# A change to a kernel

A Trainium2 kernel in Tile for eight cores. Each change is traced through the code before it is run; then its result is given, and at the end why.

## The inputs

From the reference program:

~~~python
kernel_name = 'mk_decoder_postln_d1_seqx_r4_22f595'
~~~

The reference program's inputs, by name, type and shape, before any split over the cores:

~~~text
x: bfloat16 [8, 256, 256]
ctx_768: bfloat16 [8, 77, 192]
L0_attn_W_qkv: bfloat16 [256, 768]
L0_attn_W_out: bfloat16 [256, 256]
L0_xattn_Wq: bfloat16 [256, 256]
L0_xattn_bq: bfloat16 [256]
L0_xattn_Wk: bfloat16 [192, 256]
L0_xattn_bk: bfloat16 [256]
L0_xattn_Wv: bfloat16 [192, 256]
L0_xattn_bv: bfloat16 [256]
L0_ffn_expert_sel: bfloat16 [32, 256]
L0_ffn_keys: bfloat16 [32, 256, 128]
L0_ffn_values: bfloat16 [32, 128, 256]
~~~

## The kernel

This version passes the check below.

~~~python
import concourse.bass as bass
import concourse.tile as tile
from concourse import mybir
from concourse.libnrt import PhysicalAddress, get_dma_mask_from_physical, logical_to_physical_core_id
BF = mybir.dt.bfloat16
F32 = mybir.dt.float32
I32 = mybir.dt.int32
AF = mybir.ActivationFunctionType
OP = mybir.AluOpType
AX = mybir.AxisListType
ET = mybir.EngineType
CORES = ("core_a", "core_b", "hbm")
NEG = -1e30
EPS = 1e-5
def input_shard_spec():
    return {"x": (CORES, None, None), "ctx_768": (CORES, None, None)}
def kernel(tc, ins, outs):
    nc = tc.nc
    PE, V, S, G = nc.tensor, nc.vector, nc.scalar, nc.gpsimd
    with (
        tc.sbuf_pool(name="const", bufs=1) as const,
        tc.sbuf_pool(name="work", bufs=3) as work,
        tc.sbuf_pool(name="small", bufs=6) as small,
        tc.psum_pool(name="big", bufs=4) as big,
        tc.psum_pool(name="misc", bufs=2) as misc,
        tc.psum_pool(name="accp", bufs=2) as accp,
        tc.tile_pool(name="dram", bufs=1, space=bass.MemoryType.DRAM) as dram,
    ):
        x_sb = const.tile([128, 2, 256], BF, name="x_sb")
        nc.sync.dma_start(out=x_sb[:], in_=ins["x"][0].rearrange("(t p) d -> p t d", p=128))
        wq_in = ins["L0_attn_W_qkv"].rearrange("(c p) n -> p c n", p=128)
        wqkv = []
        for i in range(3):
            wqkv.append(const.tile([128, 2, 256], BF, name=f"wqkv{i}"))
        nc.scalar.dma_start(out=wqkv[1][:], in_=wq_in[:, :, 256:512])
        nc.sync.dma_start(out=wqkv[0][:], in_=wq_in[:, :, 0:256])
        nc.sync.dma_start(out=wqkv[2][:], in_=wq_in[:, :, 512:768])
        wout = const.tile([128, 2, 256], BF, name="wout")
        nc.sync.dma_start(out=wout[:], in_=ins["L0_attn_W_out"].rearrange("(c p) n -> p c n", p=128))
        ctx = const.tile([77, 192], BF, name="ctx")
        nc.sync.dma_start(out=ctx[:], in_=ins["ctx_768"][0])
        xwq = const.tile([128, 2, 256], BF, name="xwq")
        nc.sync.dma_start(out=xwq[:], in_=ins["L0_xattn_Wq"].rearrange("(c p) n -> p c n", p=128))
        xwk = const.tile([96, 2, 256], BF, name="xwk")
        nc.sync.dma_start(out=xwk[:], in_=ins["L0_xattn_Wk"].rearrange("(c p) n -> p c n", p=96))
        xwv = const.tile([97, 2, 256], BF, name="xwv")
        nc.sync.dma_start(out=xwv[0:96], in_=ins["L0_xattn_Wv"].rearrange("(c p) n -> p c n", p=96))
        nc.sync.dma_start(out=xwv[96:97, 0, :], in_=ins["L0_xattn_bv"].rearrange("(o n) -> o n", o=1))
        bk = const.tile([128, 2], BF, name="bk")
        nc.sync.dma_start(out=bk[:], in_=ins["L0_xattn_bk"].rearrange("(c p) -> p c", p=128))
        bq = const.tile([128, 2], BF, name="bq")
        nc.sync.dma_start(out=bq[:], in_=ins["L0_xattn_bq"].rearrange("(c p) -> p c", p=128))
        sel = const.tile([32, 256], BF, name="sel")
        nc.sync.dma_start(out=sel[:], in_=ins["L0_ffn_expert_sel"][:, :])
        keys = []
        vals = []
        for q in range(4):
            kt = const.tile([128, 8, 2, 128], BF, name=f"keys{q}")
            nc.sync.dma_start(out=kt[:], in_=ins["L0_ffn_keys"][8 * q:8 * q + 8].rearrange("e (p c) f -> p e c f", c=2))
            keys.append(kt)
        for q in range(4):
            vt = const.tile([128, 8, 256], BF, name=f"vals{q}")
            nc.sync.dma_start(out=vt[:], in_=ins["L0_ffn_values"][8 * q:8 * q + 8].rearrange("e f v -> f e v"))
            vals.append(vt)
        S.preload_act_table_set("natural_log_exp_and_others")
        warm = const.tile([128, 512], BF, name="warm")
        V.memset(warm[:], 0.0)
        ident = const.tile([128, 128], BF, name="ident")
        G.memset(ident[:], 0.0)
        G.affine_select(out=ident[:], in_=ident[:], pattern=[[-1, 128]], compare_op=OP.not_equal, fill=1.0, base=0, channel_multiplier=1)
        pidx = const.tile([128, 1], I32, name="pidx")
        G.iota(pidx[:], pattern=[[0, 1]], base=0, channel_multiplier=1)
        mask1 = const.tile([128, 128], BF, name="mask1")
        G.memset(mask1[:], 0.0)
        for h in range(2):
            m = mask1[64 * h:64 * h + 64, :]
            G.affine_select(out=m, in_=m, pattern=[[1, 128]], compare_op=OP.is_gt, fill=NEG, base=0, channel_multiplier=-1)
            G.affine_select(out=m, in_=m, pattern=[[-1, 128]], compare_op=OP.is_ge, fill=NEG, base=64, channel_multiplier=1)
        mask0 = const.tile([128, 128], BF, name="mask0")
        G.tensor_copy(mask0[:], mask1[:])
        G.memset(mask0[:, 0:64], NEG)
        nsel = const.tile([128, 4], BF, name="nsel")
        G.memset(nsel[:], 0.0)
        for g in range(4):
            n = nsel[32 * g:32 * g + 32]
            G.affine_select(out=n, in_=n, pattern=[[-1, 4]], compare_op=OP.not_equal, fill=-1.0, base=0, channel_multiplier=1)
        cen = const.tile([128, 2, 256], BF, name="cen")
        G.memset(cen[:], -1.0 / 256)
        for k in range(2):
            G.affine_select(out=cen[:, k, :], in_=cen[:, k, :], pattern=[[-1, 256]], compare_op=OP.not_equal, fill=255.0 / 256, base=128 * k, channel_multiplier=1)
        gath = const.tile([128, 2, 7, 256], BF, name="gath")
        G.memset(gath[:], 0.0)
        mbufs = {}
        for t in range(2):
            for pr in range(2):
                mb = const.tile([128, 4, 32], BF, name=f"mbuf{t}{pr}")
                V.memset(mb[:], 0.0)
                mbufs[t, pr] = mb
        pbit = const.tile([128, 1], I32, name="pbit")
        hm = const.tile([128, 2], F32, name="hm")
        eps = const.tile([128, 1], F32, name="eps")
        V.memset(eps[:], EPS)
        gates_t = []
        for t in range(2):
            gt = const.tile([128, 36], F32, name=f"gates{t}")
            for i in range(4):
                G.memset(gt[:, 32 + i:33 + i], 2.0 + i)
            gates_t.append(gt)
        xT = const.tile([128, 2, 320], BF, name="xT")
        V.memset(xT[:, :, 0:64], 0.0)
        qT, qz, kz, kT = [], [], [], []
        for t in range(2):
            qT.append(const.tile([128, 2, 128], BF, name=f"qT{t}"))
            qz.append(const.tile([128, 2, 2, 128], BF, name=f"qz{t}"))
            kz.append(const.tile([128, 2, 2, 192], BF, name=f"kz{t}"))
            kT.append(const.tile([128, 2, 192], BF, name=f"kT{t}"))
        V.memset(kz[0][:, :, :, 0:64], 0.0)
        V.memset(kT[0][:, :, 0:64], 0.0)
        V4 = const.tile([128, 4, 16, 17], BF, name="V4")
        V.memset(V4[:, :, :, 16:17], 1.0)
        cT = const.tile([97, 2, 77], BF, name="cT")
        V.memset(cT[96:97, :, :], 1.0)
        with tc.manual_schedule(engines={ET.PE, ET.DVE, ET.Activation, ET.Pool}):
            def warmup(n):
                w = big.tile([128, 256], F32, name="ps_b")
                for _ in range(n):
                    PE.matmul(w[:], lhsT=warm[:, 0:128], rhs=warm[:, 0:256], start=True, stop=True)
            def dummy(ap, n, start=False):
                for _ in range(n):
                    PE.matmul(ap, lhsT=warm[:, 0:128], rhs=warm[:, 0:256], start=start, stop=False, skip_group_check=True)
            V.tensor_single_scalar(out=pbit[:], in_=pidx[:], scalar=16, op=OP.bitwise_and)
            V.tensor_scalar(out=hm[:, 0:1], in0=pbit[:], scalar1=-1.0 / 16, scalar2=1.0, op0=OP.mult, op1=OP.add)
            V.tensor_scalar(out=hm[:, 1:2], in0=pbit[:], scalar1=1.0 / 16, scalar2=None, op0=OP.mult)
            warmup(9)
            px = [misc.tile([128, 2, 128], BF, name="ps_m") for c in range(2)]
            for c in range(2):
                for t in range(2):
                    PE.transpose(px[c][:, t, :], x_sb[:, t, 128 * c:128 * c + 128], ident[:])
            V.tensor_copy(xT[:, 0, 64:320], px[0][:].rearrange("p t n -> p (t n)"))
            S.activation(xT[:, 1, 64:320], px[1][:].rearrange("p t n -> p (t n)"), AF.Copy)
            warmup(2)
            psk = []
            for m in range(2):
                pk = big.tile([128, 256], F32, name="ps_b")
                for c in range(2):
                    PE.matmul(pk[:], lhsT=wqkv[1][:, c, 128 * m:128 * m + 128], rhs=xT[:, c, 64:320], start=c == 0, stop=c == 1)
                psk.append(pk)
            psq = misc.tile([128, 2, 256], F32, name="ps_m")
            for m in range(2):
                for c in range(2):
                    PE.matmul(psq[:, m, :], lhsT=wqkv[0][:, c, 128 * m:128 * m + 128], rhs=xT[:, c, 64:320], start=c == 0, stop=c == 1)
            wo = const.tile([128, 2, 256], BF, name="wo")
            def center_wout():
                wsum = small.tile([128, 2], F32, name="wsum")
                junk = work.tile([128, 256], BF, name="junkw")
                for k in range(2):
                    S.activation(junk[:], wout[:, k, :], AF.Copy, scale=1.0 / 256, accum_out=wsum[:, k:k + 1])
                return wsum
            def center_wout2(wsum):
                for k in range(2):
                    G.tensor_scalar(out=wo[:, k, :], in0=wout[:, k, :], scalar1=wsum[:, k:k + 1], scalar2=None, op0=OP.subtract)
            def ts(j):
                return (slice(0, 128), slice(64, 192)) if j == 0 else (slice(64, 256), slice(0, 192))
            def q_evac(j):
                S.activation(qT[j][:], psq[:, :, 128 * j:128 * j + 128], AF.Copy)
            def kz_evac(j):
                t, s = ts(j)
                n = t.stop - t.start
                for c in range(2):
                    V.tensor_tensor(out=kz[j][:, c, :, s], in0=psk[c][:, t].unsqueeze(1).broadcast_to([128, 2, n]), in1=hm[:].unsqueeze(2).broadcast_to([128, 2, n]), op=OP.mult)
            def kT_evac(j):
                t, s = ts(j)
                for c in range(2):
                    S.activation(kT[j][:, c, s], psk[c][:, t], AF.Copy)
            def qz_evac(j):
                for hp in range(2):
                    G.tensor_scalar(out=qz[j][:, :, hp, :], in0=qT[j][:], scalar1=hm[:, hp:hp + 1], scalar2=None, op0=OP.mult)
            def v_mm(w):
                psv = accp.tile([128, 2, 256], F32, name="acc")
                for bb in range(2):
                    b = 2 * w + bb
                    for c in range(2):
                        PE.matmul(psv[:, bb, :], lhsT=xT[:, c, 64 * b:64 * b + 128], rhs=wqkv[2][:, c, :], start=c == 0, stop=c == 1)
                return psv
            def v_evac(w, psv):
                src = psv[:].rearrange("p b (h d) -> p b h d", d=16)
                for bb in range(2):
                    S.activation(V4[:, 2 * w + bb, :, 0:16], src[:, bb], AF.Copy)
            def s_stage(j, pr):
                gs = (pr, pr + 2)
                ps = {g: big.tile([128, 4, 128], F32, name="ps_b") for g in gs}
                for par in range(2):
                    msk = mask0 if j == 0 and par == 0 else mask1
                    for g in gs:
                        r = slice(64 * (g // 2), 64 * (g // 2) + 64)
                        PE.matmul(ps[g][64 * par:64 * par + 64], lhsT=ident[r, r], rhs=msk[r].unsqueeze(1).broadcast_to([64, 4, 128]), start=True, stop=False, skip_group_check=True)
                for c in range(2):
                    for par in range(2):
                        for g in gs:
                            r = slice(32 * g, 32 * g + 32)
                            qs = 64 * par
                            PE.matmul(ps[g][64 * par:64 * par + 64, 2 * c:2 * c + 2, :], lhsT=qT[j][r, c, qs:qs + 64], rhs=kz[j][r, c, :, qs:qs + 128], start=False, stop=True, skip_group_check=True)
                return ps
            def max_stage(j, ps, g):
                V.reduce_max(out=mbufs[j, g % 2][:, g, 0:4], in_=ps[g][:], axis=AX.X)
            def tr_pe(j, pr, n=0):
                pm = misc.tile([128, 128], BF, name="ps_m")
                for _ in range(n):
                    PE.transpose(pm[:], warm[:, 0:128], ident[:])
                PE.transpose(pm[:], mbufs[j, pr][:].rearrange("p g i -> p (g i)"), ident[:])
                return pm
            def tr_evac(pm):
                mT = work.tile([128, 128], BF, name="mT")
                V.tensor_copy(mT[:], pm[:])
                return mT
            def t_pre(j, pr):
                gs = (pr, pr + 2)
                ps = {g: big.tile([128, 4, 2, 64], F32, name="ps_b") for g in gs}
                for par in range(2):
                    msk = mask0 if j == 0 and par == 0 else mask1
                    for g in gs:
                        r = slice(64 * (g // 2), 64 * (g // 2) + 64)
                        PE.matmul(ps[g][:, :, par, :], lhsT=msk[r, :], rhs=ident[r, r].unsqueeze(1).broadcast_to([64, 4, 64]), start=par == 0, stop=False, skip_group_check=True)
                for c in range(2):
                    for par in range(2):
                        for g in gs:
                            r = slice(32 * g, 32 * g + 32)
                            qs = 64 * par
                            PE.matmul(ps[g][:, 2 * c:2 * c + 2, par, :], lhsT=kT[j][r, c, qs:qs + 128], rhs=qz[j][r, c, :, qs:qs + 64], start=False, stop=False, skip_group_check=True)
                return ps
            def t_m(ps, pr, mT):
                gs = (pr, pr + 2)
                for i in range(4):
                    for g in gs:
                        r = slice(32 * g, 32 * g + 32)
                        PE.matmul(ps[g][:, i, :, :].rearrange("p a q -> p (a q)"), lhsT=nsel[r, i:i + 1].broadcast_to([32, 128]), rhs=mT[r, :], start=False, stop=True, skip_group_check=True)
            def exp_stage(ps, g):
                p = work.tile([128, 4, 2, 64], BF, name="p", bufs=4)
                S.activation(p[:], ps[g][:], AF.Exp, scale=0.25)
                return p
            def av_stage(j, po, g, p):
                for i in range(4):
                    h = 8 * (i // 2) + 2 * g + i % 2
                    for par in range(2):
                        PE.matmul(po[64 * par:64 * par + 64, h, :], lhsT=p[:, i, par, :], rhs=V4[:, 2 * j + par, h, :], start=True, stop=True)
            def xset1():
                pcs = accp.tile([128, 4, 78], BF, name="acc")
                for c in range(2):
                    PE.transpose(pcs[0:96, c, 0:77], ctx[:, 96 * c:96 * c + 96], ident[0:77, 0:77])
                for c in range(2):
                    PE.transpose(pcs[:, 2 + c, 0:32], sel[:, c::2], ident[0:32, 0:32])
                S.activation(cT[0:96], pcs[0:96, 0:2, 0:77], AF.Copy)
                selT = const.tile([128, 2, 32], BF, name="selT")
                S.activation(selT[:], pcs[:, 2:4, 0:32], AF.Copy, scale=-1.0)
                pw = accp.tile([128, 2, 2, 128], BF, name="acc")
                for hc in range(2):
                    for dc in range(2):
                        PE.transpose(pw[:, hc, dc, :], xwq[:, dc, 128 * hc:128 * hc + 128], ident[:])
                wqT = const.tile([128, 2, 256], BF, name="wqT")
                S.activation(wqT[:], pw[:].rearrange("p h d n -> p h (d n)"), AF.Copy)
                return wqT, selT
            def xset2k():
                pk = accp.tile([128, 2, 77], F32, name="acc")
                for m in range(2):
                    for c in range(2):
                        PE.matmul(pk[:, m, :], lhsT=xwk[:, c, 128 * m:128 * m + 128], rhs=cT[0:96, c, :], start=c == 0, stop=c == 1)
                return pk
            def xset2k_evac(pk):
                kcT = const.tile([128, 2, 77], BF, name="kcT")
                for m in range(2):
                    V.tensor_scalar(out=kcT[:, m, :], in0=pk[:, m, :], scalar1=bk[:, m:m + 1], scalar2=None, op0=OP.add)
                return kcT
            def xset2v():
                pv = accp.tile([77, 256], F32, name="acc")
                PE.matmul(pv[:], lhsT=cT[0:97, 0, :], rhs=xwv[0:97, 0, :], start=True, stop=False)
                PE.matmul(pv[:], lhsT=cT[0:96, 1, :], rhs=xwv[0:96, 1, :], start=False, stop=True)
                junk = work.tile([77, 256], BF, name="junkv")
                vsum = small.tile([77, 1], F32, name="vsum")
                S.activation(junk[:], pv[:], AF.Copy, accum_out=vsum[:])
                vmean = small.tile([77, 1], F32, name="vmean")
                S.activation(vmean[:], vsum[:], AF.Copy, scale=-1.0 / 256)
                vc = const.tile([77, 256], BF, name="vc")
                S.activation(vc[:], pv[:], AF.Identity, bias=vmean[:])
                return vc
            def xset3(wqT, kcT):
                pa = misc.tile([128, 3, 77], F32, name="ps_m")
                for c in range(2):
                    for hc in range(2):
                        PE.matmul(pa[:, c, :], lhsT=wqT[:, hc, c::2], rhs=kcT[:, hc, :], start=hc == 0, stop=hc == 1)
                for hc in range(2):
                    PE.matmul(pa[:, 2, :], lhsT=bq[:, hc:hc + 1].broadcast_to([128, 128]), rhs=kcT[:, hc, :], start=hc == 0, stop=hc == 1)
                A = const.tile([128, 2, 77], BF, name="A")
                S.activation(A[:], pa[:, 0:2, :], AF.Copy, scale=1.0 / 16)
                c0 = const.tile([128, 77], F32, name="c0")
                S.activation(c0[:], pa[:, 2, :], AF.Copy, scale=1.0 / 16)
                return A, c0
            class Tok:
                pass
            def norm_stage(j, po):
                rd = small.tile([128, 16], F32, name="rd")
                V.reciprocal(rd[:].unsqueeze(2), po[:, :, 16:17])
                o = work.tile([128, 256], BF, name="o")
                V.tensor_tensor(out=o[:].rearrange("p (h d) -> p h d", d=16), in0=po[:, :, 0:16], in1=rd[:].unsqueeze(2).broadcast_to([128, 16, 16]), op=OP.mult)
                return o
            def proj_stage(j, o):
                pt = misc.tile([128, 2, 128], BF, name="ps_m")
                for c in range(2):
                    PE.transpose(pt[:, c, :], o[:, 128 * c:128 * c + 128], ident[:])
                oT = work.tile([128, 2, 128], BF, name="oT")
                V.tensor_copy(oT[:], pt[:])
                return oT
            def resid_mm(j):
                k_ = Tok()
                acc = accp.tile([128, 512], F32, name="acc")
                k_.T = acc[:, 0:256].rearrange("p (c n) -> p c n", c=2)
                k_.tok = acc[:, 256:512]
                xs = slice(64 + 128 * j, 192 + 128 * j)
                for k in range(2):
                    PE.matmul(k_.tok, lhsT=xT[:, k, xs], rhs=cen[:, k, :], start=k == 0, stop=False, skip_group_check=True)
                for c in range(2):
                    for k in range(2):
                        PE.matmul(k_.T[:, c, :], lhsT=cen[:, k, c::2], rhs=xT[:, k, xs], start=False, stop=False, skip_group_check=True)
                return k_
            def proj_mm(j, k_, oT):
                for k in range(2):
                    PE.matmul(k_.tok, lhsT=oT[:, k, :], rhs=wo[:, k, :], start=False, stop=False, skip_group_check=True)
                for c in range(2):
                    for k in range(2):
                        PE.matmul(k_.T[:, c, :], lhsT=wo[:, k, c::2], rhs=oT[:, k, :], start=False, stop=False, skip_group_check=True)
            def stat1(k_, mid=lambda: None):
                junk = work.tile([128, 256], BF, name="junk")
                ss = small.tile([128, 1], F32, name="ss")
                S.activation(junk[:], k_.tok, AF.Square, accum_out=ss[:])
                k_.r1T = work.tile([128, 2, 128], BF, name="r1T")
                S.activation(k_.r1T[:], k_.T, AF.Copy)
                lnv = small.tile([128, 1], F32, name="lnv")
                S.activation(lnv[:], ss[:], AF.Ln, scale=1.0 / 256, bias=eps[:])
                k_.mid = mid()
                k_.rs1 = small.tile([128, 1], F32, name="rs1")
                S.activation(k_.rs1[:], lnv[:], AF.Exp, scale=-0.5)
                k_.sg1 = small.tile([128, 1], F32, name="sg1")
                S.activation(k_.sg1[:], lnv[:], AF.Exp, scale=0.5)
                k_.e2 = small.tile([128, 1], F32, name="e2")
                k_.ss1 = ss
            def score_pe(k_, n=0):
                ps = misc.tile([128, 256], F32, name="ps_m")
                dummy(ps[:], n, True)
                ps = ps[:, 0:77]
                for c in range(2):
                    PE.matmul(ps, lhsT=k_.r1T[:, c, :], rhs=A[:, c, :], start=c == 0, stop=c == 1)
                return ps
            def score_soft(k_, ps):
                s = work.tile([128, 77], F32, name="s2")
                V.scalar_tensor_tensor(out=s[:], in0=ps, scalar=k_.rs1[:], in1=c0[:], op0=OP.mult, op1=OP.add)
                nm = small.tile([128, 1], F32, name="nm")
                V.reduce_max(out=nm[:], in_=s[:], axis=AX.X, negate=True)
                return s, nm
            def score_exp(s, nm):
                p = work.tile([128, 77], BF, name="p2")
                den = small.tile([128, 1], F32, name="den")
                S.activation(p[:], s[:], AF.Exp, bias=nm[:], accum_out=den[:])
                return p, den
            def score_norm(k_, p, den):
                rd = small.tile([128, 1], F32, name="rd2")
                V.reciprocal(rd[:], den[:])
                pn = work.tile([128, 77], BF, name="pn")
                V.tensor_scalar(out=pn[:], in0=p[:], scalar1=rd[:], scalar2=k_.sg1[:], op0=OP.mult, op1=OP.mult)
                V.tensor_scalar(out=k_.e2[:], in0=k_.ss1[:], scalar1=EPS / 256, scalar2=EPS * EPS, op0=OP.mult, op1=OP.add)
                return pn
            def xav_stage(k_, pn, n=0):
                pt = misc.tile([77, 128], BF, name="ps_m")
                for _ in range(n):
                    PE.transpose(pt[:], warm[:, 0:77], ident[:])
                PE.transpose(pt[:], pn[:], ident[:])
                pts = work.tile([77, 128], BF, name="pts2")
                V.tensor_copy(pts[:], pt[:])
                for c in range(2):
                    PE.matmul(k_.T[:, c, :], lhsT=vc[:, c::2], rhs=pts[:], start=False, stop=True, skip_group_check=True)
                k_.r2T = work.tile([128, 2, 128], BF, name="r2T")
                V.tensor_copy(k_.r2T[:], k_.T)
                k_.pts = pts
            def tok_mm(k_):
                PE.matmul(k_.tok, lhsT=k_.pts[:], rhs=vc[:], start=False, stop=False, skip_group_check=True)
            def stat2(k_):
                junk = work.tile([128, 256], BF, name="junk")
                ss = small.tile([128, 1], F32, name="ss")
                S.activation(junk[:], k_.tok, AF.Square, accum_out=ss[:])
                lnv = small.tile([128, 1], F32, name="lnv")
                S.activation(lnv[:], ss[:], AF.Ln, scale=1.0 / 256, bias=k_.e2[:])
                k_.rs2 = small.tile([128, 1], F32, name="rs2")
                S.activation(k_.rs2[:], lnv[:], AF.Exp, scale=-0.5)
                k_.ss2 = ss
            def eps3(k_):
                k_.e3 = small.tile([128, 1], F32, name="e3")
                V.scalar_tensor_tensor(out=k_.e3[:], in0=k_.ss2[:], scalar=1.0 / 256, in1=k_.e2[:], op0=OP.mult, op1=OP.add)
                V.tensor_scalar(out=k_.e3[:], in0=k_.e3[:], scalar1=EPS, scalar2=None, op0=OP.mult)
            def router_bank(n):
                ps = misc.tile([128, 256], F32, name="ps_m")
                dummy(ps[:], n, True)
                return ps
            def router_pe(k_, ps):
                for c in range(2):
                    PE.matmul(ps[:, 0:32], lhsT=k_.r2T[:, c, :], rhs=selT[:, c, :], start=c == 0, stop=c == 1)
            def router_stage(t, k_, ps):
                ez = small.tile([128, 32], F32, name="ez")
                S.activation(ez[:], ps[:, 0:32], AF.Exp, scale=k_.rs2[:])
                return ez
            def gates1(t, ez):
                ez1 = small.tile([128, 32], F32, name="ez1")
                V.tensor_scalar_add(ez1[:], ez[:], 1.0)
                gt = gates_t[t]
                V.reciprocal(gt[:, 0:32], ez1[:])
                top = small.tile([128, 8], F32, name="top")
                V.max(top[:], gt[:])
                return gt, top
            def gates2(gt, top):
                rep = small.tile([128, 36], F32, name="rep")
                V.match_replace(out=rep[:], in_to_replace=top[:], in_values=gt[:], imm_value=0.0)
                gf = work.tile([128, 32], BF, name="gf")
                V.tensor_tensor(out=gf[:], in0=gt[:, 0:32], in1=rep[:, 0:32], op=OP.subtract)
                return gf
            def gate_stage(t, gf):
                pt = misc.tile([32, 128], BF, name="ps_m")
                PE.transpose(pt[:], gf[:], ident[:])
                gT = work.tile([32, 128], BF, name="gT")
                V.tensor_copy(gT[:], pt[:])
                gd = dram.tile([32, 128], BF, name=f"gd{t}")
                nc.sync.dma_start(out=gd[:], in_=gT[:])
                gb = const.tile([128, 32, 128], BF, name=f"gb{t}")
                for a, b in ((0, 8), (8, 16), (16, 32)):
                    nc.sync.dma_start(out=gb[:, a:b], in_=gd[a:b, :].unsqueeze(0).broadcast_to([128, b - a, 128]))
                return gb
            def ffn1(t, k_, q):
                ph = big.tile([128, 4, 128], F32, name="ps_b")
                for i in range(4):
                    e = 4 * q + i
                    for c in range(2):
                        PE.matmul(ph[:, i, :], lhsT=keys[e // 8][:, e % 8, c, :], rhs=k_.r2T[:, c, :], start=c == 0, stop=c == 1)
                return ph
            def relu(t, q, ph, dve=False):
                h = const.tile([128, 4, 128], BF, name=f"h{t}{q}")
                if dve:
                    V.tensor_scalar_max(h[:], ph[:], 0.0)
                else:
                    S.activation(h[:], ph[:], AF.Relu)
                return h
            def gate_mul(h, gbs, q):
                hT = work.tile([128, 4, 128], BF, name="hT", bufs=5)
                V.tensor_tensor(out=hT[:], in0=h[:], in1=gbs[:, 4 * q:4 * q + 4, :], op=OP.mult)
                return hT
            def ffn2(k_, hT, q):
                for i in range(4):
                    e = 4 * q + i
                    PE.matmul(k_.tok, lhsT=hT[:, i, :], rhs=vals[e // 8][:, e % 8, :], start=False, stop=e == 31, skip_group_check=True)
            def final_stage(k_):
                k_.mv = mv = small.tile([128, 2], F32, name="mv")
                st = small.tile([128, 6], F32, name="st")
                V.bn_stats(st[:], k_.tok)
                V.bn_aggr(mv[:], st[:])
                lnv = small.tile([128, 1], F32, name="lnv")
                S.activation(lnv[:], mv[:, 1:2], AF.Ln, bias=k_.e3[:])
                k_.rs = small.tile([128, 1], F32, name="rs")
                S.activation(k_.rs[:], lnv[:], AF.Exp, scale=-0.5)
            def final_apply(k_):
                y = work.tile([128, 256], BF, name="y")
                V.tensor_scalar(out=y[:], in0=k_.tok, scalar1=k_.mv[:, 0:1], scalar2=k_.rs[:], op0=OP.subtract, op1=OP.mult)
                return y
            wsum = center_wout()
            kz_evac(0)
            q_evac(0)
            qz_evac(0)
            center_wout2(wsum)
            pv0 = v_mm(0)
            kz_evac(1)
            q_evac(1)
            kT_evac(0)
            kT_evac(1)
            s00 = s_stage(0, 0)
            max_stage(0, s00, 0)
            max_stage(0, s00, 2)
            pv1 = v_mm(1)
            v_evac(0, pv0)
            v_evac(1, pv1)
            s01 = s_stage(0, 1)
            qz_evac(1)
            wqT, selT = xset1()
            m00 = tr_pe(0, 0)
            max_stage(0, s01, 1)
            m00 = tr_evac(m00)
            max_stage(0, s01, 3)
            t00 = t_pre(0, 0)
            t_m(t00, 0, m00)
            p0 = exp_stage(t00, 0)
            p2 = exp_stage(t00, 2)
            pk = xset2k()
            m01 = tr_evac(tr_pe(0, 1, 2))
            kcT = xset2k_evac(pk)
            vc = xset2v()
            s10 = s_stage(1, 0)
            max_stage(1, s10, 0)
            max_stage(1, s10, 2)
            t01 = t_pre(0, 1)
            t_m(t01, 1, m01)
            p1 = exp_stage(t01, 1)
            p3 = exp_stage(t01, 3)
            A, c0 = xset3(wqT, kcT)
            po0 = accp.tile([128, 16, 17], F32, name="acc")
            av_stage(0, po0, 0, p0)
            m10 = tr_evac(tr_pe(1, 0))
            s11 = s_stage(1, 1)
            av_stage(0, po0, 2, p2)
            av_stage(0, po0, 1, p1)
            av_stage(0, po0, 3, p3)
            max_stage(1, s11, 1)
            o0 = norm_stage(0, po0)
            t10 = t_pre(1, 0)
            t_m(t10, 0, m10)
            oT0 = proj_stage(0, o0)
            p0 = exp_stage(t10, 0)
            p2 = exp_stage(t10, 2)
            k0 = resid_mm(0)
            max_stage(1, s11, 3)
            proj_mm(0, k0, oT0)
            stat1(k0)
            m11 = tr_evac(tr_pe(1, 1))
            t11 = t_pre(1, 1)
            ps = score_pe(k0)
            pden = score_soft(k0, ps)
            t_m(t11, 1, m11)
            p1 = exp_stage(t11, 1)
            pden = score_exp(*pden)
            p3 = exp_stage(t11, 3)
            po1 = accp.tile([128, 16, 17], F32, name="acc")
            av_stage(1, po1, 0, p0)
            av_stage(1, po1, 2, p2)
            av_stage(1, po1, 1, p1)
            pn0 = score_norm(k0, *pden)
            xav_stage(k0, pn0, 8)
            av_stage(1, po1, 3, p3)
            rp = router_bank(2)
            ph = [ffn1(0, k0, 0)]
            o1 = norm_stage(1, po1)
            tok_mm(k0)
            oT1 = proj_stage(1, o1)
            router_pe(k0, rp)
            h0 = [relu(0, 0, ph[0])]
            k1 = resid_mm(1)
            proj_mm(1, k1, oT1)
            stat2(k0)
            ph.append(ffn1(0, k0, 1))
            eps3(k0)
            stat1(k1, lambda: router_stage(0, k0, rp))
            ez0 = k1.mid
            gf0 = gates2(*gates1(0, ez0))
            ph.append(ffn1(0, k0, 2))
            h0.append(relu(0, 1, ph[1]))
            ps = score_pe(k1)
            ph.append(ffn1(0, k0, 3))
            pden = score_exp(*score_soft(k1, ps))
            gb0 = gate_stage(0, gf0)
            h0.append(relu(0, 2, ph[2]))
            h0.append(relu(0, 3, ph[3]))
            ph.append(ffn1(0, k0, 4))
            pn1 = score_norm(k1, *pden)
            ph.append(ffn1(0, k0, 5))
            h0.append(relu(0, 4, ph[4]))
            h0.append(relu(0, 5, ph[5]))
            xav_stage(k1, pn1)
            ph.append(ffn1(0, k0, 6))
            ph.append(ffn1(0, k0, 7))
            h0.append(relu(0, 6, ph[6]))
            ph.append(ffn1(1, k1, 0))
            rp = router_bank(0)
            router_pe(k1, rp)
            tok_mm(k1)
            h0.append(relu(0, 7, ph[7], True))
            stat2(k1)
            eps3(k1)
            ez1 = router_stage(1, k1, rp)
            h1 = [relu(1, 0, ph[8])]
            gf1 = gates2(*gates1(1, ez1))
            for q in range(1, 8):
                ph.append(ffn1(1, k1, q))
                h1.append(relu(1, q, ph[8 + q], q in (3, 5)))
                if q == 4:
                    gb1 = gate_stage(1, gf1)
            hts = [gate_mul(h0[q], gb0, q) for q in range(4)]
            for q in range(8):
                if q + 4 < 8:
                    hts.append(gate_mul(h0[q + 4], gb0, q + 4))
                else:
                    hts.append(gate_mul(h1[q - 4], gb1, q - 4))
                ffn2(k0, hts[q], q)
            final_stage(k0)
            for q in range(8):
                if q + 4 < 8:
                    hts.append(gate_mul(h1[q + 4], gb1, q + 4))
                if q == 2:
                    y0 = final_apply(k0)
                ffn2(k1, hts[8 + q], q)
            final_stage(k1)
            y1 = final_apply(k1)
        ys = (y0, y1)
        with tc.collective(replica_groups=[list(range(8))], shared_outs=[gath[:]], sems=2) as cc:
            for t in range(2):
                for arm in tc.SwitchCoreId([ET.Pool], n=128):
                    rank = arm.logical % 8
                    cores = [logical_to_physical_core_id(arm.logical - rank + r, arm.node_id_4) for r in range(8)]
                    root = PhysicalAddress.from_phys(cores[0], node_id=arm.node_id_4)
                    if rank == 0:
                        total = sum(bin(get_dma_mask_from_physical(cores[r], cores[0])).count("1") for r in range(1, 8))
                        if t == 0:
                            cc.wait_entry_barrier(synchronizes=[])
                        cc.wait_inc(cc.sems[t], total, acquire=[gath[:, t]])
                    else:
                        cc.remote_dma(
                            gath[:, t, rank - 1, :], ys[t][:], remote_sem=cc.sems[t], pid=root.pnc, routing_id=arm.pa.rid,
                            dma_engine_mask=get_dma_mask_from_physical(cores[rank], cores[0]),
                        )
        for t in range(2):
            tok = slice(128 * t, 128 * t + 128)
            nc.scalar.dma_start(out=outs[0][0, tok, :], in_=ys[t][:])
            nc.sync.dma_start(out=outs[0][1:8, tok, :].rearrange("r p d -> p r d"), in_=gath[:, t])
~~~

## The check

Each version is built for the chip and then run in the instruction-level simulator with its race detector on. The run must end, and the outputs must be finite and agree with the reference within bounds. A version can fail by a data race, a semaphore race, a deadlock, NaN or inf, wrong values, a read of memory that it has not written, or a refusal by the build. The simulator fills memory that was never written with NaN and refuses most reads of bytes that still belong to an earlier tile. Tile gives a tile its slot at its first write; tiles of one tag take their slots in the order in which the code first writes them, while other ready work may be reordered; a deadlock over slots is found when the kernel is built.

## Change 1, to the kernel above

~~~diff
--- before.py
+++ after.py
@@ -367,18 +367,21 @@
                 V.tensor_scalar(out=pn[:], in0=p[:], scalar1=rd[:], scalar2=k_.sg1[:], op0=OP.mult, op1=OP.mult)
                 V.tensor_scalar(out=k_.e2[:], in0=k_.ss1[:], scalar1=EPS / 256, scalar2=EPS * EPS, op0=OP.mult, op1=OP.add)
                 return pn
-            def xav_stage(k_, pn, n=0):
+            def xav_stage(k_, pn, n=0, fill=lambda: None, after=lambda: None):
                 pt = misc.tile([77, 128], BF, name="ps_m")
                 for _ in range(n):
                     PE.transpose(pt[:], warm[:, 0:77], ident[:])
                 PE.transpose(pt[:], pn[:], ident[:])
                 pts = work.tile([77, 128], BF, name="pts2")
                 V.tensor_copy(pts[:], pt[:])
+                fill()
                 for c in range(2):
                     PE.matmul(k_.T[:, c, :], lhsT=vc[:, c::2], rhs=pts[:], start=False, stop=True, skip_group_check=True)
                 k_.r2T = work.tile([128, 2, 128], BF, name="r2T")
+                res = after()
                 V.tensor_copy(k_.r2T[:], k_.T)
                 k_.pts = pts
+                return res
             def tok_mm(k_):
                 PE.matmul(k_.tok, lhsT=k_.pts[:], rhs=vc[:], start=False, stop=False, skip_group_check=True)
             def stat2(k_):
@@ -405,9 +408,10 @@
                 ez = small.tile([128, 32], F32, name="ez")
                 S.activation(ez[:], ps[:, 0:32], AF.Exp, scale=k_.rs2[:])
                 return ez
-            def gates1(t, ez):
+            def gates1(t, ez, mid=lambda: None):
                 ez1 = small.tile([128, 32], F32, name="ez1")
                 V.tensor_scalar_add(ez1[:], ez[:], 1.0)
+                mid()
                 gt = gates_t[t]
                 V.reciprocal(gt[:, 0:32], ez1[:])
                 top = small.tile([128, 8], F32, name="top")
@@ -416,6 +420,8 @@
             def gates2(gt, top):
                 rep = small.tile([128, 36], F32, name="rep")
                 V.match_replace(out=rep[:], in_to_replace=top[:], in_values=gt[:], imm_value=0.0)
+                return gt, rep
+            def gates3(gt, rep):
                 gf = work.tile([128, 32], BF, name="gf")
                 V.tensor_tensor(out=gf[:], in0=gt[:, 0:32], in1=rep[:, 0:32], op=OP.subtract)
                 return gf
@@ -457,10 +463,8 @@
                 st = small.tile([128, 6], F32, name="st")
                 V.bn_stats(st[:], k_.tok)
                 V.bn_aggr(mv[:], st[:])
-                lnv = small.tile([128, 1], F32, name="lnv")
-                S.activation(lnv[:], mv[:, 1:2], AF.Ln, bias=k_.e3[:])
                 k_.rs = small.tile([128, 1], F32, name="rs")
-                S.activation(k_.rs[:], lnv[:], AF.Exp, scale=-0.5)
+                G.tensor_scalar(out=k_.rs[:], in0=mv[:, 1:2], scalar1=k_.e3[:], scalar2=-0.5, op0=OP.add, op1=OP.pow)
             def final_apply(k_):
                 y = work.tile([128, 256], BF, name="y")
                 V.tensor_scalar(out=y[:], in0=k_.tok, scalar1=k_.mv[:, 0:1], scalar2=k_.rs[:], op0=OP.subtract, op1=OP.mult)
@@ -551,38 +555,42 @@
             eps3(k0)
             stat1(k1, lambda: router_stage(0, k0, rp))
             ez0 = k1.mid
-            gf0 = gates2(*gates1(0, ez0))
             ph.append(ffn1(0, k0, 2))
             h0.append(relu(0, 1, ph[1]))
             ps = score_pe(k1)
             ph.append(ffn1(0, k0, 3))
-            pden = score_exp(*score_soft(k1, ps))
-            gb0 = gate_stage(0, gf0)
+            pden = []
+            g0 = gates1(0, ez0, lambda: pden.extend(score_soft(k1, ps)))
+            pden = score_exp(*pden)
             h0.append(relu(0, 2, ph[2]))
+            ph.append(ffn1(0, k0, 4))
             h0.append(relu(0, 3, ph[3]))
-            ph.append(ffn1(0, k0, 4))
+            g0 = gates2(*g0)
             pn1 = score_norm(k1, *pden)
+            gf0 = gates3(*g0)
             ph.append(ffn1(0, k0, 5))
             h0.append(relu(0, 4, ph[4]))
             h0.append(relu(0, 5, ph[5]))
-            xav_stage(k1, pn1)
-            ph.append(ffn1(0, k0, 6))
+            gb0 = xav_stage(k1, pn1, 0, lambda: ph.append(ffn1(0, k0, 6)), lambda: gate_stage(0, gf0))
             ph.append(ffn1(0, k0, 7))
             h0.append(relu(0, 6, ph[6]))
-            ph.append(ffn1(1, k1, 0))
             rp = router_bank(0)
             router_pe(k1, rp)
             tok_mm(k1)
+            stat2(k1)
+            ph.append(ffn1(1, k1, 0))
             h0.append(relu(0, 7, ph[7], True))
-            stat2(k1)
             eps3(k1)
             ez1 = router_stage(1, k1, rp)
-            h1 = [relu(1, 0, ph[8])]
-            gf1 = gates2(*gates1(1, ez1))
+            h1 = []
             for q in range(1, 8):
                 ph.append(ffn1(1, k1, q))
-                h1.append(relu(1, q, ph[8 + q], q in (3, 5)))
-                if q == 4:
+                if q == 1:
+                    h1.append(relu(1, 0, ph[8], True))
+                h1.append(relu(1, q, ph[8 + q], q in (4, 6)))
+                if q == 1:
+                    gf1 = gates3(*gates2(*gates1(1, ez1)))
+                if q == 5:
                     gb1 = gate_stage(1, gf1)
             hts = [gate_mul(h0[q], gb0, q) for q in range(4)]
             for q in range(8):
~~~

### Trace

1. The diff, in order.
   - `xav_stage` gains `fill()` between the `pts` copy and the `k_.T` matmuls, and `after()` between the naming of `r2T` and its first write. It returns `after()`'s result. Tags: `ps_m`, `pts2`, `r2T`, and the `acc` bank.
   - `gates1` gains `mid()` after the `ez1` write. `gates2` now returns `(gt, rep)`, and `gates3` holds the subtraction.
   - `final_stage` drops two Activation instructions and tag `lnv`. Pool now computes `k_.rs` with add and pow on [128,1] F32.
   - Main sequence, token block 0: gates, score, ffn1 and relu are reordered, and `gate_stage(0)` runs inside `xav_stage(k1)`.
   - Main sequence, block 1: `stat2(k1)` precedes `ffn1(1, k1, 0)`. `relu(1,0)` goes to VectorE inside the loop, with q 4 and 6 there too. `gates1..3` run at q=1 and `gate_stage(1)` at q=5.

2. Python names and indices. `pden = []` is followed by a lambda calling `pden.extend(score_soft(k1, ps))`. It runs inside `gates1`, while `pden` is still the list and `ps` is still `score_pe(k1)`, so the list becomes `[s, nm]`. `score_exp(*pden)` rebinds it to `(p, den)`, which `score_norm(k1, *pden)` takes. `g0` goes from `(gt, top)` to `(gt, rep)`, matching `gates2(*g0)` and `gates3(*g0)`. `gf0` exists before the lambda that reads it, and `gb0` receives `res`. The earlier `xav_stage(k0, pn0, 8)` uses the defaults and its result is ignored.

3. Is `ph` still indexed correctly? Appends run 0, 1, 2, 3, 4, 5, then 6 in `fill`, then 7, then `(1,0)` as index 8. `relu(0, 6, ph[6])` follows the fill. In the loop at q=1, `ph[9]` is appended, then `h1` gets `relu(1, 0, ph[8], True)` and `relu(1, 1, ph[9])`. At q=4, `ph[12]` goes into `h1[4]`; at q=7, `ph[15]` goes into `h1[7]`. Every `h{t}{q}` is written once, so the 8 entries read by `gate_mul` are in the right places.

4. Can tag `ps_b`, four banks, deadlock? It is enough for each `ph[n]` that `ph[n-4]` and the tiles before it have been read.
   - `ph[2]` and `ph[3]` need the two `t11` tiles, read by the `p1` and `p3` exps well before.
   - `ph[4]` needs `relu(0,0)`, which is before `stat2(k0)` on ScalarE. `ph[5]` needs `relu(0,1)`, which precedes `score_exp`.
   - `ph[6]` needs `relu(0,2)`, which follows `score_exp`. That waits on `score_soft`, on VectorE after the `ez1` add. The add needs `router_stage(0)`, earlier in `stat1(k1)`; `score_soft` needs `score_pe(k1)`, earlier on TensorE than `ffn1(0,6)`. No edge returns to `ffn1(0,6)`.
   - `ph[7]` needs `relu(0,3)`; `ph[8]` waits at most for `relu(0,4)`; `ph[9]` waits at most for `relu(0,5)`. All stand earlier.
   - `ph[11]` waits at most for VectorE `relu(0,7)`, before `eps3(k1)`, and the earlier relus. `ph[12]` waits at most for VectorE `relu(1,0)`, issued at q=1 ahead of the gates, and the earlier relus. `ph[15]` waits at most for `relu(1,3)` on ScalarE and the earlier relus.
   
   The graph stays acyclic.

5. Tag `ps_m`, two banks. First writes run: `rp` of k0, `proj_stage(1)`, score of k1, `pt` in `xav_stage(k1)`, gate 0, `rp` of k1, gate 1. The score tile takes the slot of `rp` k0 (read by `router_stage`) or of the projection tile (read by the `oT` copy); both reads come first. The xav `pt` needs the other of these. Gate 0 needs the score tile, read by `scalar_tensor_tensor` in `score_soft`, before `pn1` exists. `rp` of k1 needs the xav `pt`, freed by `V.tensor_copy(pts[:], pt[:])`. Gate 1 needs gate 0, freed by the `gT` copy. Each release precedes its taker.

6. Does the nested `gate_stage` hang VectorE against TensorE? TensorE order: transpose of `pn`, `ffn1(0,6)`, two `k_.T` matmuls, transpose of `gf0`, `ffn1(0,7)`. VectorE order: `pts` copy, `gT` copy, `r2T` copy. The `gT` copy waits for the `gf0` transpose, behind matmuls that need only `pts`, already copied. `gf0` is written by `gates3` before `xav_stage`. The `r2T` copy needs only those matmuls. No cycle.

7. Does `r2T` get its bytes before being read? `work.tile` only names it; `V.tensor_copy(k_.r2T[:], k_.T)` writes it after `after()`. `ffn1(0,6)` and `ffn1(0,7)` read k0's `r2T`, one of three slots, and only two such tiles exist. `router_pe(k1)` and `ffn1(1, ...)` come after the copy.

8. PSUM bank sharing and bits. `fill` writes a `ps_b` bank with `start=c == 0`, which clears that bank only; the Trainium skill's PSUM page gives the zero region as one bank by the written quadrants. The `acc` bank holding `k1.T` and `k1.tok` sees no new start. `tok_mm(k1)` still follows the `r2T` copy, and `stat2(k1)` still follows `tok_mm`; these are accesses to one tile, tracked per bank. Moving `ffn1(1,0)` after `stat2` changes only ScalarE's place relative to another bank.

9. VectorE reads. `score_norm(k1)` needs `den` from `score_exp`, placed on ScalarE before `relu(0,2)`; VectorE's preceding `match_replace` needs only `top` and `gt`. `k1.e2` is written there, before `stat2(k1)` reads it as bias. `eps3(k1)` needs `ss2` from that `stat2`, traced earlier. At q=1, `gates1(1, ez1)` reads `ez1` from `router_stage(1)`, traced before the loop.

10. The Pool instruction. Operands `mv[:, 1:2]`, `k_.e3[:]` and `k_.rs[:]` are all SBUF F32 [128,1], so Pool touches no PSUM. The form with a pointer `scalar1` appears in `qz_evac`; the immediate -0.5 and `op1=OP.pow` are new. The Trainium skill does not say whether Pool accepts pow, so some build risk stays open. Values: `add` gives variance plus the positive `e3`, and the power -0.5 gives the same quantity as the removed Ln and Exp(-0.5). The base is positive, so no NaN arises. `bn_aggr` and `eps3` write the inputs; `final_apply` reads `k_.rs` across engines under a tracked dependency. Earlier Pool work is long finished, and the remote transfers come after `y`.

11. Remaining space and gates. Small tags keep their sizes and counts. `gates_t` columns 32 to 35 stay preset, and `gf` holds two tiles in three slots. `gb0` is still named before the first `gate_mul`, and `gb1` at q=5 before its first use.

12. Forecast: a pass. The riskiest new access is the `gate_stage` nested before the `r2T` copy; the TensorE order in step 6 closes it. The residual doubt is Pool's pow.

Verdict before the run: it passes the check (chance of passing: 86 in 100).

### Result

The version was refused by the build.

~~~text
AssertionError: tensor_scalar on nc.gpsimd: op0=add and op1=pow must each be one of bypass, add, subtract, mult, max, min, is_equal, is_gt, is_ge, is_le, is_lt, the Pool engine's TENSOR_SCALAR op set (neuron-cc: NCC_IXCG966 "Instruction engine check failed (Pool)"; a bit-vector op pair is a Vector-engine-only form there, NCC_IBIR766). not_equal and the bit-vector ops run on nc.vector.tensor_scalar; divide, pow, mod and abs_max on neither engine's tensor_scalar
~~~

## Trying a fix

Step 10 left this open: the message refuses `op1=OP.pow` on `nc.gpsimd`, in `final_stage`'s `k_.rs` line; `op0=add` is listed as legal. VectorE's `tensor_scalar` has no pow either, so the -0.5 power needs ScalarE's Ln and Exp again. No other printed line uses pow; the reordering stays.

~~~diff
--- before.py
+++ after.py
@@ -464,6 +464,8 @@
                 V.bn_stats(st[:], k_.tok)
                 V.bn_aggr(mv[:], st[:])
+                lnv = small.tile([128, 1], F32, name="lnv")
+                S.activation(lnv[:], mv[:, 1:2], AF.Ln, bias=k_.e3[:])
                 k_.rs = small.tile([128, 1], F32, name="rs")
-                G.tensor_scalar(out=k_.rs[:], in0=mv[:, 1:2], scalar1=k_.e3[:], scalar2=-0.5, op0=OP.add, op1=OP.pow)
+                S.activation(k_.rs[:], lnv[:], AF.Exp, scale=-0.5)
             def final_apply(k_):
                 y = work.tile([128, 256], BF, name="y")
~~~

Ln with bias `k_.e3` and Exp with scale -0.5 give the same inverse root, from the preloaded table set and with both instructions accepted in the version before the change. Tag `lnv` already exists with six slots, so no space is added. ScalarE reaches them after its last relu, and their inputs come from VectorE, so no cycle arises. The remaining risk is the reordered gates and slots, never run so far; their releases still precede their takers. Chance of passing: 92 in 100.

The patched version passed the check.

The pass confirms that the `op1=OP.pow` line was the fault and that the reordered kernel runs cleanly in the simulator, though it was not run on a chip. The patch cures the fault for the check and gives up the move of `k_.rs` from ScalarE to Pool. "needs ScalarE's Ln and Exp again" says too much: the message rules out `tensor_scalar` alone; that pair is the form already proven here.

## Why change 1 failed

The case turns on a rule that the build's message states: each op of a `tensor_scalar` on Pool has to be in that engine's set, one by one, so a legal first op does not carry a second. Shapes, memories and dependencies play no part. Before the change, `final_stage` formed the root from `Ln` and `Exp` activations, which ScalarE's tables provide, and Pool's `tensor_scalar` lines used `OP.mult` and `OP.subtract` alone.

On a chip. The build refuses this version, so no program exists and nothing reaches a chip.

The trace in hindsight. Step 10 picked out the right instruction and called its second op new, but then turned to values and ordering. Step 12 kept the point only as "residual doubt" behind 86 percent.

The precedent cited, `qz_evac`, shows a pointer `scalar1` with `op0=OP.mult`, and no instruction of the passing kernel, on any engine, uses `pow`. Those lines could not prove a refusal, but they left the op without support, while the removed `Ln` and `Exp` form was proven. The exact op set is known from the message.

Step 12 also ranked the nested `gate_stage` as riskiest, although step 6 had already closed it. Steps 4 to 6, on slots and engine order, hold: the patched version keeps that reordering and passed.

One sentence of step 8 misreads the diff: placing `ffn1(1, k1, 0)` after `stat2(k1)` changes TensorE's order, not ScalarE's. It now stands behind `router_pe(k1)` and `tok_mm(k1)`, which does no harm, since its `ps_b` bank is a different one.

To carry over. When a change moves arithmetic to Pool's `tensor_scalar`, check `op0` and `op1` each against the op set in the message; `pow` is refused there and on VectorE's `tensor_scalar`. An op that no passing line uses is an open build risk, whatever its shapes.
